# Finer synchronization around the phase boundary, LoRA staging, pad clears and the final projection loads, with a few side steps moved

A Trainium2 kernel in raw Bass for eight cores, reviewed for correctness before it was run.

## The reference

~~~python
import numpy as np
import jax
import jax.numpy as jnp
def _softmax(x, axis=-1):
    return jax.nn.softmax(x, axis=axis)
def _gelu(x):
    return jax.nn.gelu(x, approximate=True)
def _silu(x):
    return jax.nn.silu(x)
def _sigmoid(x):
    return jax.nn.sigmoid(x)
def _layernorm(x, axis=-1, eps=1e-5):
    m = jnp.mean(x, axis=axis, keepdims=True)
    v = jnp.var(x, axis=axis, keepdims=True)
    return (x - m) / jnp.sqrt(v + eps)
def _scatter_add(tgt, idx, src, axis=0):
    return tgt.at[idx].add(src)
def _segment_sum(src, seg, n):
    return jax.ops.segment_sum(src, seg, n)
kernel_name = 'mk_recurrent_d1_jaxref_4096_e75b58'
def setup_inputs(seed: int = 0):
    np.random.seed(seed)
    _w = jnp.asarray
    def _L0_attn_setup():
        import jax, jax.numpy as jnp
        import numpy as np
        HID = 4096
        H = 128
        P = 64
        N = 128
        G = 8
        K = 4
        CH = 128
        INTER = H * P
        CONV_DIM = INTER + 2 * G * N
        PROJ = INTER + CONV_DIM + H
        EPS = 1e-05
        def segsum(x):
            T = x.shape[-1]
            xe = jnp.repeat(x[..., None], T, axis=-1)
            strict = jnp.tril(jnp.ones((T, T), bool), -1)
            s = jnp.cumsum(jnp.where(strict, xe, 0.0), axis=-2)
            keep = jnp.tril(jnp.ones((T, T), bool), 0)
            return jnp.where(keep, s, -jnp.inf)
        def _mamba2(hidden_states, in_proj_w, conv_w, conv_b, dt_bias, A_log, D, norm_weight, out_proj_w):
            b, L, _ = hidden_states.shape
            nchunk = L // CH
            proj = hidden_states @ in_proj_w.T
            gate, hBC, dt = jnp.split(proj, [INTER, INTER + CONV_DIM], axis=-1)
            xp = jnp.pad(hBC.transpose(0, 2, 1), ((0, 0), (0, 0), (K - 1, 0)))
            xc = jax.lax.conv_general_dilated(xp, conv_w, (1,), 'VALID', feature_group_count=CONV_DIM, dimension_numbers=('NCW', 'OIW', 'NCW'))
            hBC = jax.nn.silu((xc + conv_b[None, :, None]).transpose(0, 2, 1))
            hs, Bx, Cx = jnp.split(hBC, [INTER, INTER + G * N], axis=-1)
            A = -jnp.exp(A_log)
            dt = jax.nn.softplus(dt + dt_bias)
            hs = hs.reshape(b, L, H, P)
            rep = H // G
            Bm = jnp.tile(Bx.reshape(b, L, G, N), (1, 1, rep, 1))
            Cm = jnp.tile(Cx.reshape(b, L, G, N), (1, 1, rep, 1))
            D_res = D[None, None, :, None] * hs
            X = (hs * dt[..., None]).reshape(b, nchunk, CH, H, P)
            A_dt = (A[None, None, :] * dt).reshape(b, nchunk, CH, H).transpose(0, 3, 1, 2)
            Bc = Bm.reshape(b, nchunk, CH, H, N)
            Cc = Cm.reshape(b, nchunk, CH, H, N)
            A_cs = jnp.cumsum(A_dt, axis=-1)
            Lmat = jnp.exp(segsum(A_dt))
            Gm = jnp.einsum('bclhn,bcshn->bclsh', Cc, Bc)
            M = Gm * Lmat.transpose(0, 2, 3, 4, 1)
            Y_diag = jnp.einsum('bclsh,bcshp->bclhp', M, X)
            decay_states = jnp.exp(A_cs[..., -1:] - A_cs)
            B_decay = Bc * decay_states.transpose(0, 2, 3, 1)[..., None]
            states = jnp.einsum('bclhn,bclhp->bchpn', B_decay, X)
            states = jnp.concatenate([jnp.zeros_like(states[:, :1]), states], axis=1)
            A_last = jnp.pad(A_cs[..., -1], ((0, 0), (0, 0), (1, 0)))
            decay_chunk = jnp.exp(segsum(A_last)).transpose(0, 3, 2, 1)
            new_states = jnp.einsum('bzjh,bzhpn->bjhpn', decay_chunk, states)
            prev_states = new_states[:, :-1]
            sdo = jnp.exp(A_cs).transpose(0, 2, 3, 1)
            Y_off = jnp.einsum('bclhn,bchpn->bclhp', Cc, prev_states) * sdo[..., None]
            y = (Y_diag + Y_off).reshape(b, L, H, P) + D_res
            scan_out = y.reshape(b, L, INTER)
            xg = scan_out * jax.nn.silu(gate)
            xr = xg.reshape(b, L, G, INTER // G)
            xr = xr * jax.lax.rsqrt(jnp.mean(xr * xr, axis=-1, keepdims=True) + EPS)
            normed = xr.reshape(b, L, INTER) * norm_weight
            return normed @ out_proj_w.T
        key = jax.random.key(seed)
        ks = jax.random.split(key, 6)
        b, L = (2, 2048)
        hidden_states = jax.random.normal(ks[0], (b, L, HID), jnp.float32)
        in_proj_w = jax.random.normal(ks[1], (PROJ, HID), jnp.float32) * HID ** (-0.5)
        conv_w = jax.random.normal(ks[2], (CONV_DIM, 1, K), jnp.float32) * 0.2
        conv_b = jax.random.normal(ks[3], (CONV_DIM,), jnp.float32) * 0.02
        dt_bias = jnp.ones((H,), jnp.float32)
        A_log = jnp.log(jnp.arange(1, H + 1, dtype=jnp.float32))
        D = jnp.ones((H,), jnp.float32)
        norm_weight = jnp.ones((INTER,), jnp.float32)
        out_proj_w = jax.random.normal(ks[4], (HID, INTER), jnp.float32) * INTER ** (-0.5)
        return dict(hidden_states=hidden_states, in_proj_w=in_proj_w, conv_w=conv_w, conv_b=conv_b, dt_bias=dt_bias, A_log=A_log, D=D, norm_weight=norm_weight, out_proj_w=out_proj_w)
    _L0_attn_in = _L0_attn_setup()
    def _L0_ffn_setup():
        import jax, jax.numpy as jnp
        import numpy as np
        IMAGE_START_POS = 34
        Q_START = IMAGE_START_POS + 576 + 1
        Q_END = -1
        LORA_ALPHA = 32
        LORA_RANK = 16
        SCALING = LORA_ALPHA / LORA_RANK
        key = jax.random.key(seed)
        ks = jax.random.split(key, 7)
        B_, S, D, O, E, R = (4, 2048, 4096, 4096, 8, LORA_RANK)
        s = 0.02
        return {'x': jax.random.normal(ks[0], (B_, S, D), jnp.float32), 'W': jax.random.normal(ks[1], (O, D), jnp.float32) * s, 'b': jax.random.normal(ks[2], (O,), jnp.float32) * s, 'A': jax.random.normal(ks[3], (E, R, D), jnp.float32) * s, 'B': jax.random.normal(ks[4], (E, O, R), jnp.float32) * s, 'router_W': jax.random.normal(ks[5], (E, D), jnp.float32) * s, 'router_b': jax.random.normal(ks[6], (E,), jnp.float32) * s}
    _L0_ffn_in = _L0_ffn_setup()
    _d = {
        "L0_attn_hidden_states": _L0_attn_in["hidden_states"],
        "L0_attn_in_proj_w": _L0_attn_in["in_proj_w"],
        "L0_attn_conv_w": _L0_attn_in["conv_w"],
        "L0_attn_conv_b": _L0_attn_in["conv_b"],
        "L0_attn_dt_bias": _L0_attn_in["dt_bias"],
        "L0_attn_A_log": _L0_attn_in["A_log"],
        "L0_attn_D": _L0_attn_in["D"],
        "L0_attn_norm_weight": _L0_attn_in["norm_weight"],
        "L0_attn_out_proj_w": _L0_attn_in["out_proj_w"],
        "L0_ffn_W": _L0_ffn_in["W"],
        "L0_ffn_b": _L0_ffn_in["b"],
        "L0_ffn_A": _L0_ffn_in["A"],
        "L0_ffn_B": _L0_ffn_in["B"],
        "L0_ffn_router_W": _L0_ffn_in["router_W"],
        "L0_ffn_router_b": _L0_ffn_in["router_b"],
    }
    _x0 = _d["L0_attn_hidden_states"]
    _d["L0_attn_hidden_states"] = jax.random.normal(jax.random.fold_in(jax.random.key(seed), 1), (4, 2048, 4096), dtype=_x0.dtype)
    del _x0
    return _d
def reference(L0_attn_hidden_states, L0_attn_in_proj_w, L0_attn_conv_w, L0_attn_conv_b, L0_attn_dt_bias, L0_attn_A_log, L0_attn_D, L0_attn_norm_weight, L0_attn_out_proj_w, L0_ffn_W, L0_ffn_b, L0_ffn_A, L0_ffn_B, L0_ffn_router_W, L0_ffn_router_b):
    def _L0_attn_ref(hidden_states, in_proj_w, conv_w, conv_b, dt_bias, A_log, D, norm_weight, out_proj_w):
        import jax, jax.numpy as jnp
        import numpy as np
        HID = 4096
        H = 128
        P = 64
        N = 128
        G = 8
        K = 4
        CH = 128
        INTER = H * P
        CONV_DIM = INTER + 2 * G * N
        PROJ = INTER + CONV_DIM + H
        EPS = 1e-05
        def segsum(x):
            T = x.shape[-1]
            xe = jnp.repeat(x[..., None], T, axis=-1)
            strict = jnp.tril(jnp.ones((T, T), bool), -1)
            s = jnp.cumsum(jnp.where(strict, xe, 0.0), axis=-2)
            keep = jnp.tril(jnp.ones((T, T), bool), 0)
            return jnp.where(keep, s, -jnp.inf)
        def _mamba2(hidden_states, in_proj_w, conv_w, conv_b, dt_bias, A_log, D, norm_weight, out_proj_w):
            b, L, _ = hidden_states.shape
            nchunk = L // CH
            proj = hidden_states @ in_proj_w.T
            gate, hBC, dt = jnp.split(proj, [INTER, INTER + CONV_DIM], axis=-1)
            xp = jnp.pad(hBC.transpose(0, 2, 1), ((0, 0), (0, 0), (K - 1, 0)))
            xc = jax.lax.conv_general_dilated(xp, conv_w, (1,), 'VALID', feature_group_count=CONV_DIM, dimension_numbers=('NCW', 'OIW', 'NCW'))
            hBC = jax.nn.silu((xc + conv_b[None, :, None]).transpose(0, 2, 1))
            hs, Bx, Cx = jnp.split(hBC, [INTER, INTER + G * N], axis=-1)
            A = -jnp.exp(A_log)
            dt = jax.nn.softplus(dt + dt_bias)
            hs = hs.reshape(b, L, H, P)
            rep = H // G
            Bm = jnp.tile(Bx.reshape(b, L, G, N), (1, 1, rep, 1))
            Cm = jnp.tile(Cx.reshape(b, L, G, N), (1, 1, rep, 1))
            D_res = D[None, None, :, None] * hs
            X = (hs * dt[..., None]).reshape(b, nchunk, CH, H, P)
            A_dt = (A[None, None, :] * dt).reshape(b, nchunk, CH, H).transpose(0, 3, 1, 2)
            Bc = Bm.reshape(b, nchunk, CH, H, N)
            Cc = Cm.reshape(b, nchunk, CH, H, N)
            A_cs = jnp.cumsum(A_dt, axis=-1)
            Lmat = jnp.exp(segsum(A_dt))
            Gm = jnp.einsum('bclhn,bcshn->bclsh', Cc, Bc)
            M = Gm * Lmat.transpose(0, 2, 3, 4, 1)
            Y_diag = jnp.einsum('bclsh,bcshp->bclhp', M, X)
            decay_states = jnp.exp(A_cs[..., -1:] - A_cs)
            B_decay = Bc * decay_states.transpose(0, 2, 3, 1)[..., None]
            states = jnp.einsum('bclhn,bclhp->bchpn', B_decay, X)
            states = jnp.concatenate([jnp.zeros_like(states[:, :1]), states], axis=1)
            A_last = jnp.pad(A_cs[..., -1], ((0, 0), (0, 0), (1, 0)))
            decay_chunk = jnp.exp(segsum(A_last)).transpose(0, 3, 2, 1)
            new_states = jnp.einsum('bzjh,bzhpn->bjhpn', decay_chunk, states)
            prev_states = new_states[:, :-1]
            sdo = jnp.exp(A_cs).transpose(0, 2, 3, 1)
            Y_off = jnp.einsum('bclhn,bchpn->bclhp', Cc, prev_states) * sdo[..., None]
            y = (Y_diag + Y_off).reshape(b, L, H, P) + D_res
            scan_out = y.reshape(b, L, INTER)
            xg = scan_out * jax.nn.silu(gate)
            xr = xg.reshape(b, L, G, INTER // G)
            xr = xr * jax.lax.rsqrt(jnp.mean(xr * xr, axis=-1, keepdims=True) + EPS)
            normed = xr.reshape(b, L, INTER) * norm_weight
            return normed @ out_proj_w.T
        return _mamba2(hidden_states, in_proj_w, conv_w, conv_b, dt_bias, A_log, D, norm_weight, out_proj_w)
    def _L0_ffn_ref(x, W, b, A, B, router_W, router_b):
        import jax, jax.numpy as jnp
        import numpy as np
        IMAGE_START_POS = 34
        Q_START = IMAGE_START_POS + 576 + 1
        Q_END = -1
        LORA_ALPHA = 32
        LORA_RANK = 16
        SCALING = LORA_ALPHA / LORA_RANK
        x_q = x[:, Q_START:Q_END, :]
        q = x_q.mean(axis=1)
        logits = q @ router_W.T + router_b
        routing = jax.nn.softmax(logits, axis=-1)
        base = x @ W.T + b
        t = jnp.einsum('bsd,erd->bser', x, A)
        lora = jnp.einsum('bser,eor,be->bso', t, B, routing) * SCALING
        return base + lora
    x = L0_attn_hidden_states
    xn = _layernorm(x, axis=-1)
    s = _L0_attn_ref(xn, L0_attn_in_proj_w, L0_attn_conv_w, L0_attn_conv_b, L0_attn_dt_bias, L0_attn_A_log, L0_attn_D, L0_attn_norm_weight, L0_attn_out_proj_w)
    g = _silu(_L0_ffn_ref(xn, L0_ffn_W, L0_ffn_b, L0_ffn_A, L0_ffn_B, L0_ffn_router_W, L0_ffn_router_b))
    x = x + s * g
    return x
~~~

## The kernel before

This version passed the check below.

Parts that the change does not touch are left out, as marked.

~~~python
import contextlib
import numpy as np
import ml_dtypes
import concourse.bass as bass
import concourse.mybir as mybir
from concourse.bass_utils import run_bass_kernel_spmd
F32 = mybir.dt.float32
BF16 = mybir.dt.bfloat16
AF = mybir.ActivationFunctionType
ALU = mybir.AluOpType
AX = mybir.AxisListType
HID = 4096
H = 128
G = 8
CH = 128
INTER = 8192
T = 1024
W = 1152
NCH = 8
NB = 64
EPS = 1e-5
SCALING = 2.0
QWIN = 1436.0
def look_back(b):
    return (0, 48, 64, 92, 100, 104, 104, 104)[b] if b < 8 else (116, 118, 120, 121)[min(b // 8, 4) - 1]
class Queue:
    def __init__(self, st, nc, name):
        self.name = name
        self.sem = st.enter_context(nc.semaphore("s_" + name))
        self.n = 0
        self.todo = []
        self.passed = {}
    def wait(self, *toks):
        for tok in toks:
            if tok is None:
# ... lines 36 to 40 left out
            self.todo.append(lambda e, s=sem, v=v: e.wait_ge(s, v))
    def op(self, fn, *toks):
        self.wait(*toks)
        self.n += 1
        self.todo.append(lambda e, f=fn, s=self.sem: f(e).then_inc(s, 1))
        return (self.sem, self.n)
    def mute(self, fn, *toks):
        self.wait(*toks)
        self.todo.append(lambda e, f=fn: f(e))
    def now(self):
        return (self.sem, self.n)
class Port:
    def __init__(self, st, nc, name):
        self.sem = st.enter_context(nc.semaphore("d_" + name))
        self.n = 0
    def go(self, q, out, in_, *toks):
        q.wait(*toks)
        self.n += 16
        q.todo.append(lambda e, o=out, i=in_, s=self.sem: e.dma_start(out=o, in_=i).then_inc(s, 16))
        return (self.sem, self.n)
    def now(self):
        return (self.sem, self.n)
def build_nc():
    nc = bass.Bass("TRN2", target_bir_lowering=False)
    def ext(name, shape, dt=F32):
        return nc.dram_tensor(name, shape, dt, kind="ExternalInput").ap()
    def scratch(name, shape, dt):
        return nc.dram_tensor(name, shape, dt, kind="Internal").ap()
# ... lines 69 to 92 left out
    outT = nc.dram_tensor("outT", [HID, T], F32, kind="ExternalOutput").ap()
# ... lines 94 to 107 left out
    with st:
        SY = Queue(st, nc, "sync")
        GP = Queue(st, nc, "gpsimd")
        PE = Queue(st, nc, "tensor")
        V = Queue(st, nc, "vector")
        A = Queue(st, nc, "scalar")
        PORTS = []
# ... lines 115 to 118 left out
        bank = [st.enter_context(nc.psum_tensor(f"bank{i}", [128, 512], F32)) for i in range(8)]
# ... lines 120 to 157 left out
        XZ = base + 6400
        assert top[0] <= XZ
        WZ = XZ + 32 * W * 2
        Z = WZ + 4 * 8192
# ... lines 162 to 205 left out
        FZ = Z + 16384
# ... lines 207 to 270 left out
        def product(i, c0, n, toks=(), extra=None):
# ... lines 272 to 274 left out
            wsb = wr[i % 4]
            PE.wait(w_ld[i], group_free[p], *toks)
            for k in range(32):
                last = k == 31 and extra is None
# ... lines 279 to 301 left out
        THIRDS = [(0, 384), (384, 384), (768, 384)]
# ... lines 303 to 305 left out
        CTHIRDS = [(125, 259), (384, 384), (768, 384)]
        HALVES = [(128, 512), (640, 512)]
        xt_free = [None, None, None]
        xh_free = [None, None]
        def stats(n, xb, ld):
            i = n % 2
            V.wait(ld, c_v)
            for j in range(8):
                s = V.op(lambda e, j=j: e.bn_stats(bst[i][:, j * 6:(j + 1) * 6],
# ... lines 315 to 329 left out
        def q_sum(i, s, col):
            PE.wait(s, i_ld)
            for k in range(32):
                f = lambda e, k=k, first=(qn[0] == 0): e.matmul(
# ... lines 334 to 348 left out
        def transpose_tile(ti, s):
            i = ti % 2
            PE.wait(s, i_ld)
            for kb in range(4):
                pbf = bank[2 + kb][:, :].bitcast(BF16)
                PE.wait(tr_free[kb])
                for j in range(8):
                    k = kb * 8 + j
# ... lines 357 to 361 left out
        dt_ev = []
        def take_dt(ci, pb, tok):
            t = A.op(lambda e: e.activation(dtr[:, ci * 384:(ci + 1) * 384], pb[:, 0:384], AF.Identity,
                                            bias=dtb_sb[:, 0:1]), tok, c_ld)
# ... lines 366 to 370 left out
        def take_hbc(cols, key, u, c00=None):
            c00 = cols[0][0] if c00 is None else c00
            def take(ci, pb, tok):
                c0, n = cols[ci]
                t = A.op(lambda e: e.activation(hb[u][:, 3 + c0 - c00:3 + c0 - c00 + n], pb[:, 0:n], AF.Copy),
# ... lines 376 to 380 left out
        later = []
        def first_piece(si, ci):
            cols, take = first[si]
            gen = product(si, *cols[ci], toks=tuple(tr_free))
# ... lines 385 to 432 left out
        def conv(cf, n, dst, ev, free, u=0, sh=0):
            w = convw_sb[:, cf * 4:cf * 4 + 4]
            src = hb[u]
            s = V.op(lambda e: e.tensor_scalar(cacc[:, 0:n], src[:, sh:sh + n], w[:, 0:1], None, ALU.mult),
                     ev, conv_free[0], pad[0], c_ld)
            for k in (1, 2, 3):
                s = V.op(lambda e, k=k: e.scalar_tensor_tensor(cacc[:, 0:n], src[:, sh + k:sh + k + n],
                                                               w[:, k:k + 1], cacc[:, 0:n],
                                                               ALU.mult, ALU.add), s)
            hb_free[u] = s
            s = A.op(lambda e: e.activation(dst, cacc[:, 0:n], AF.Silu, bias=convb_sb[:, cf:cf + 1]),
                     s, *free)
            conv_free[0] = s
            return s
        bf, cf_ = hsT
        own_ln = (xt_free[0], xt_free[1], xt_free[2])
        b_tok = [conv(64, W, bf[:, :], hb_ev["B0"], ())]
# ... lines 450 to 480 left out
        def tables(src, off, dst, neg, rdy):
            for hf in range(2):
                p = 3 + hf
                PE.wait(rdy, tb_free[hf], tr_free[hf + 1])
                for j in range(4):
                    c = hf * 4 + j
# ... lines 487 to 497 left out
        def window_flag():
# ... lines 499 to 504 left out
            fl["pe"] = tok
        pBt, pGt, pCt, ptl = port("Bt"), [port("Gt0"), port("Gt1")], port("Ct"), port("tl")
        bc = {"b": None, "g0": None, "g1": None, "c": None, "bt": tr_free[0], "b_pe": None, "bt_pe": None}
        bc["c"] = pCt.go(SY, scr_C[0], cf_[:, 0:T], c_tok[0])
        g_free = [tr_free[3], None]
        oth = list(range(1, 8))
        pending, loaded = [], [(10, 0, oth_ld)]
        def other_load():
# ... lines 513 to 516 left out
            loaded.append((10 + ti, xb, ld))
        def other_stats():
            n, xb, ld = loaded.pop(0)
            pending.append((n, xb, ld, stats(n, xb, ld)))
        def other_norm():
            n, xb, ld, s = pending.pop(0)
            s = normalize(n, xb, ld, s)
            pending.append((n, s))
        def other_sum():
            n, s = pending.pop(0)
            xh_free[n % 2] = q_sum(n % 2, s, 8 + n - 10)
        def b_tokens(g):
            pbf = bank[2][:, :].bitcast(BF16)
            PE.wait(b_tok[0], bc["bt"])
            for j in range(8):
                f = lambda e, j=j: e.transpose(pbf[:, j * 128:(j + 1) * 128], bf[:, j * 128:(j + 1) * 128],
                                               ident_sb[:, :])
                tok = PE.op(f) if j == 7 else PE.mute(f)
            bc["bt"] = V.op(lambda e: e.tensor_copy(btst[:, :], pbf), tok, bc["b"])
            bc["b"] = pBt.go(SY, scr_B[g], btst[:, :], bc["bt"])
        def g_products(g):
            PE.wait(c_tok[0], b_tok[0])
            for hf in range(2):
                p = 5 + hf
                PE.wait(g_free[hf])
                for j in range(4):
                    c = hf * 4 + j
# ... lines 544 to 547 left out
                g_free[hf] = V.op(lambda e, hf=hf, p=p: e.tensor_tensor(
                    gstg[hf][:, :].rearrange("s (c l) -> s c l", c=4),
                    bank[p][:, :].rearrange("s (c l) -> s c l", c=4),
                    cmask_sb[:, :].rearrange("s (o l) -> s o l", o=1).broadcast_to((128, 4, 128)),
                    ALU.mult), tok, bc["g%d" % hf])
                bc["g%d" % hf] = pGt[hf].go(SY, scr_G[g][:, hf * 512:(hf + 1) * 512], gstg[hf][:, :], g_free[hf])
            bc["b_pe"] = tok
        def router():
            s = V.op(lambda e: e.tensor_copy(q_sb[:, :], bank[7][:, 0:32]), PE.now())
            PE.wait(s, c_ld)
            for k in range(32):
                f = lambda e, k=k: e.matmul(bank[7][0:1, 64:72], q_sb[:, k:k + 1], rwt_sb[:, k * 8:(k + 1) * 8],
# ... lines 560 to 579 left out
        side = {}
        step = [0]
        def put(at_step, fn, *args):
            side.setdefault(at_step, []).append((fn, args))
        def run(gen):
            for _ in gen:
                for fn, args in side.pop(step[0], []):
                    fn(*args)
                step[0] += 1
        put(2, b_tokens, 0)
        put(5, g_products, 0)
        put(9, tables, dtr, 128, dtT, False, dt_tok)
        put(13, tables, acs, 128, nacs, True, acs_tok)
        put(5, decays)
        put(18, lambda: tables(dec, 0, decT, False, fl["dec"]))
        put(20, window_flag)
        for g in range(1, 8):
            s0 = 24 * (g - 1)
            put(s0 + 22, b_tokens, g)
            if g < 7:
                put(s0 + 34, g_products, g)
        put(6, other_stats)
        put(9, other_norm)
        put(17, other_sum)
        for j in range(7):
            put(22 if j == 0 else 6 + 20 * j, other_load)
            put(35 + 20 * j, other_stats)
            put(38 + 20 * j, other_norm)
            put(46 + 20 * j, other_sum)
        for j in range(8):
            put(30 + 12 * j, zero_state, j)
        put(167, router)
        put(173, g_products, 7)
        for g in range(1, 8):
            if g == 2:
                mains += [3, 4]
                group_free[3], group_free[4] = tb_free
            c0 = look_back(g)
            run(slab(ranges(c0), take_hbc(ranges(c0), "B%d" % g, 0, 0)))
            b_tok[0] = conv(64 + g, W - c0, bf[:, c0:W], hb_ev["B%d" % g], (bc["b_pe"],), 0, c0)
            run(slab(CTHIRDS, take_hbc(CTHIRDS, "C%d" % g, 1)))
            c_tok[0] = conv(72 + g, T, cf_[:, 0:T], hb_ev["C%d" % g], (bc["b_pe"], bc["c"]), 1, 3)
            bc["c"] = pCt.go(SY, scr_C[g], cf_[:, 0:T], c_tok[0])
        def take_lora(ci, pb, tok):
            t = A.op(lambda e: e.activation(hbc[:, ci * 512:(ci + 1) * 512], pb[:, :], AF.Copy), tok, hb_free[0])
            bc["t%d" % ci] = ptl.go(SY, scr_t[:, ci * 512:(ci + 1) * 512], hbc[:, ci * 512:(ci + 1) * 512], t)
            return t
        run(slab(HALVES, take_lora))
        assert not side
        del mains[2:]
        bc_all = [bc["b"], bc["g0"], bc["g1"], bc["c"], bc["t1"]]
        flag_tok = fl["tok"]
        first_part = [V.now(), A.now(), PE.now(), *bc_all, fl["eal"], acs_st, pz.now(), pxt[0].now(), pxt[1].now()]
        PE.wait(V.now())
        for q in (V, A, SY):
            q.wait(*first_part)
        FS, FG, FP, FV, FA = (Queue(st, nc, "f_" + n) for n in ("sync", "gpsimd", "tensor", "vector", "scalar"))
        last = [None]
        def step_of(q, fn):
            last[0] = q.op(fn, last[0])
        def move(p, q, out, in_):
            last[0] = p.go(q, out, in_, last[0])
        def run_of(fns):
            for fn in fns[:-1]:
                FP.mute(fn, last[0])
            step_of(FP, fns[-1])
        fx, fw, fe = Port(st, nc, "f_x"), Port(st, nc, "f_w"), Port(st, nc, "f_e")
        def slab_of(w):
            move(fw, FG, wF[:, :], w)
            run_of([lambda e, k=k: e.matmul(bank[0][:, 0:259], wF[:, k * 128:(k + 1) * 128],
                                            xnF[:, k * 259:(k + 1) * 259], start=(k == 0), stop=(k == 31),
                                            skip_group_check=True) for k in range(32)])
        def conv_of(cf):
            w = convw_sb[:, cf * 4:cf * 4 + 4]
            step_of(FA, lambda e: e.activation(hbF[:, :], bank[0][:, 0:259], AF.Copy))
            step_of(FV, lambda e: e.tensor_scalar(caF[:, :], hbF[:, 0:256], w[:, 0:1], None, ALU.mult))
            for k in (1, 2, 3):
                step_of(FV, lambda e, k=k: e.scalar_tensor_tensor(caF[:, :], hbF[:, k:k + 256], w[:, k:k + 1],
                                                                  caF[:, :], ALU.mult, ALU.add))
            step_of(FA, lambda e: e.activation(ftF[:, :], caF[:, :], AF.Silu, bias=convb_sb[:, cf:cf + 1]))
            run_of([lambda e, c=c: e.transpose(bank[2][:, :].bitcast(BF16)[:, c * 128:(c + 1) * 128],
                                               ftF[:, c * 128:(c + 1) * 128], ident_sb[:, :]) for c in range(2)])
        step_of(FV, lambda e: e.memset(sF[:, :], 0.0))
        step_of(FV, lambda e: e.memset(xnF3[:, :, 256:259], 0.0))
        for ps in range(4):
            step_of(FV, lambda e: e.tensor_copy(xnF3[:, :, 0:3], xnF3[:, :, 256:259]))
            for u in range(2):
                r0 = ps * 256 + u * 128
                move(fx, FS, xtF[:, :], x_oth[r0:r0 + 128, :])
                for j in range(8):
                    step_of(FV, lambda e, j=j: e.bn_stats(bst[0][:, j * 6:(j + 1) * 6],
                                                          xtF[:, j * 512:(j + 1) * 512]))
                step_of(FV, lambda e: e.bn_aggr(mv[0][:, :], bst[0][:, :]))
                step_of(FA, lambda e: e.activation(sd[0][:, 0:1], mv[0][:, 1:2], AF.Sqrt, bias=beps[:, 0:1]))
                step_of(FV, lambda e: e.reciprocal(sd[0][:, 1:2], sd[0][:, 0:1]))
                step_of(FV, lambda e: e.tensor_scalar(sd[0][:, 2:3], mv[0][:, 0:1], sd[0][:, 1:2], -1.0,
                                                      ALU.mult, ALU.mult))
                step_of(FA, lambda e: e.activation(xhF[:, :], xtF[:, :], AF.Identity, bias=sd[0][:, 2:3],
                                                   scale=sd[0][:, 1:2]))
                for kb in range(4):
                    run_of([lambda e, j=j, kb=kb: e.transpose(
                        bank[2][:, :].bitcast(BF16)[:, j * 128:(j + 1) * 128],
                        xhF[:, (kb * 8 + j) * 128:(kb * 8 + j + 1) * 128], ident_sb[:, :]) for j in range(8)])
                    step_of(FV, lambda e, kb=kb, u=u: e.tensor_copy(
                        xnF3[:, kb * 8:(kb + 1) * 8, 3 + u * 128:131 + u * 128],
                        bank[2][:, :].bitcast(BF16).rearrange("p (k t) -> p k t", k=8)))
            slab_of(w_in_s[144])
            step_of(FA, lambda e: e.activation(dtF[:, :], bank[0][:, 3:259], AF.Identity, bias=dtb_sb[:, 0:1]))
            step_of(FV, lambda e: e.scalar_tensor_tensor(dmF[:, :], dtF[:, :], -1.0, dtF[:, :], ALU.mult, ALU.min))
            step_of(FA, lambda e: e.activation(dmF[:, :], dmF[:, :], AF.Exp))
            step_of(FA, lambda e: e.activation(dmF[:, :], dmF[:, :], AF.Ln, bias=bone[:, 0:1]))
            step_of(FV, lambda e: e.scalar_tensor_tensor(dtF[:, :], dtF[:, :], 0.0, dmF[:, :], ALU.max, ALU.add))
            if ps == 3:
                move(fe, FS, pmF[:, :], pmask)
                step_of(FV, lambda e: e.tensor_tensor(dtF[:, 128:256], dtF[:, 128:256], pmF[:, :], ALU.mult))
            step_of(FV, lambda e: e.tensor_scalar(dmF[:, :], dtF[:, :], acol_sb[:, 0:1], None, ALU.mult))
            for c in range(2):
                step_of(FV, lambda e, c=c: e.tensor_tensor_scan(
                    asF[:, c * 128:(c + 1) * 128], ones_sb[:, :], dmF[:, c * 128:(c + 1) * 128], 0.0,
                    ALU.mult, ALU.add))
# ... lines 700 to 702 left out
                step_of(FA, lambda e, c=c: e.activation(elF[:, c:c + 1], asF[:, c * 128 + 127:c * 128 + 128], AF.Exp))
            step_of(FV, lambda e: e.tensor_tensor(deF[:, :], deF[:, :], dtF[:, :], ALU.mult))
            run_of([lambda e, c=c: e.transpose(bank[3][:, c * 128:(c + 1) * 128], deF[:, c * 128:(c + 1) * 128],
                                               identf_sb[:, :]) for c in range(2)])
            step_of(FV, lambda e: e.tensor_copy(dTF[:, :], bank[3][:, 0:256]))
            move(fe, FS, scr_elf, elF[:, :])
            move(fe, FS, ebF[:, :], scr_elf.rearrange("h c -> (h c)").rearrange("(o f) -> o f", o=1)
                 .broadcast_to((128, 256)))
            for g in range(8):
                slab_of(w_in_s[128 + g])
                conv_of(64 + g)
                step_of(FV, lambda e, g=g: e.tensor_copy(btF[:, g * 256:(g + 1) * 256],
                                                         bank[2][:, :].bitcast(BF16)[:, 0:256]))
            for b in range(NB):
                slab_of(w_in_s[64 + b])
                conv_of(b)
                step_of(FV, lambda e, b=b: e.tensor_tensor(
                    xdF[:, :].rearrange("s (c h p) -> s c h p", h=2, p=64),
                    bank[2][:, :].bitcast(BF16)[:, 0:256].rearrange("s (c h p) -> s c h p", h=2, p=64),
                    dTF[:, :].rearrange("s (c h o) -> s c h o", h=128, o=1)[:, :, 2 * b:2 * b + 2, :]
                    .broadcast_to((128, 2, 2, 64)), ALU.mult))
                run_of([lambda e, c=c, b=b: e.matmul(
                    bank[3][:, c * 128:(c + 1) * 128], btF[:, ((b % 8) * 2 + c) * 128:((b % 8) * 2 + c + 1) * 128],
                    xdF[:, c * 128:(c + 1) * 128], start=True, stop=True, skip_group_check=True) for c in range(2)])
                for c in range(2):
                    for h in range(2):
                        step_of(FV, lambda e, b=b, c=c, h=h: e.scalar_tensor_tensor(
                            sF[:, b * 128 + h * 64:b * 128 + h * 64 + 64], sF[:, b * 128 + h * 64:b * 128 + h * 64 + 64],
                            ebF[:, (2 * b + h) * 2 + c:(2 * b + h) * 2 + c + 1],
                            bank[3][:, c * 128 + h * 64:c * 128 + h * 64 + 64], ALU.mult, ALU.add))
        move(fe, FS, scr_eh.rearrange("o h -> (o h)").rearrange("(h o) -> h o", o=1), eh_sb[:, :])
        move(fe, FS, ehF[:, :], scr_eh.broadcast_to((128, 128)))
        step_of(FV, lambda e: e.tensor_tensor(
            sF[:, :].rearrange("n (h p) -> n h p", p=64), sF[:, :].rearrange("n (h p) -> n h p", p=64),
            ehF[:, :].rearrange("n (h o) -> n h o", o=1).broadcast_to((128, 128, 64)), ALU.mult))
        move(fe, FS, scr_n0, sF[:, :])
        for q in (FS, FG, FP, FV, FA):
            q.wait(last[0])
        def where_flagged(q, fq):
            q.wait(flag_tok)
            def body(e):
                r = e.value_load(flag[0:1, 0:1])
                with e.If(r > 0):
                    for f in fq.todo:
                        f(e)
            q.todo.append(body)
        z_st = pz.now()
        SY.wait(fl["eh"], z_st)
        for q, fq in ((SY, FS), (GP, FG), (PE, FP), (V, FV), (A, FA)):
            where_flagged(q, fq)
        for old in hsT:
            V.op(lambda e, old=old: e.memset(old[:, 0:121], 0.0))
        pad[0] = V.op(lambda e: e.memset(hbc[:, 0:124], 0.0))
        hb_free[0] = pad[0]
        plb = port("lbc")
        pg = [[port(f"gcb{i}{j}") for j in range(3)] for i in range(2)]
        pyg = [port("yg0"), port("yg1")]
        pnl = [port("nl0"), port("nl1")]
        pns = [port("ns0"), port("ns1")]
        pn0 = [port("n00"), port("n01")]
        hs_tok = [None] * NB
        gate_tok = [[None, None] for _ in range(NB)]
        tk = {"y_pe": [None, None], "csdo": None, "em_v": None, "hs_use": [None, None], "gate_use": [None, None],
              "xt_free": None, "st_free": [group_free[3], group_free[4]], "y_free": [None, None], "stb": [None, None],
              "sq_v": None, "acc_pe": None, "yg_a": [None, None], "yg_st": {}, "norm_st": {}, "rstd": None,
              "rstd_use": None, "acc": None, "gcb_use": [None, None], "ss_free": None, "stt_a": [None, None],
              "lbc_ld": None}
        gcb_ld = {}
        def issue_gcb(b):
            i, g = b % 2, b % 8
            gcb_ld[b] = [pg[i][j].go(SY, gcb[i][j][:, :], src[g], tk["gcb_use"][i])
                         for j, src in enumerate((scr_G, scr_C, scr_B))]
            gcb_ld[b].append(pn0[i].go(SY, n0[i][:, :], scr_n0[:, b * 128:(b + 1) * 128], z_st, tk["gcb_use"][i]))
        def issue_lbc(b):
            tk["lbc_ld"] = plb.go(SY, lbc[:, :], scr_acs[2 * b:2 * b + 2, :].rearrange("h t -> (h t)")
                                  .rearrange("(o f) -> o f", o=1).broadcast_to((128, 2048)), tk["csdo"])
        def main_block(b):
            c0 = look_back(b)
            cols = ranges(c0)
            yield from slab(cols, take_hbc(cols, b, 0, 0))
            hs_tok[b] = conv(b, W - c0, hsT[b % 2][:, c0:W], hb_ev[b], (tk["hs_use"][b % 2],), 0, c0)
            def take_gate(ci, pb, tok):
                t = A.op(lambda e: e.activation(gsil[b % 2][:, ci * 512:(ci + 1) * 512], pb[:, :], AF.Silu),
                         tok, tk["gate_use"][b % 2])
                gate_tok[b][ci] = t
                return t
            yield from slab(HALVES, take_gate)
        def side_exp(b):
            V.wait(tk["lbc_ld"], *tk["y_pe"], *tk["stt_a"])
            for h in range(2):
                for c in range(8):
# ... lines 794 to 800 left out
        def side_x(b, part):
            i = b % 2
            pbf = bank[2][:, :].bitcast(BF16)
            lo, n = (0, 5) if part == 0 else (5, 4)
            PE.wait(hs_tok[b], tk["xt_free"])
            for j in range(n):
                f = lambda e, j=j: e.transpose(pbf[:, j * 128:(j + 1) * 128],
                                               hsT[i][:, (lo + j) * 128:(lo + j + 1) * 128], ident_sb[:, :])
                tok = PE.op(f) if j == n - 1 else PE.mute(f)
            def scaled(dst, d0, m, src0, tab):
# ... lines 811 to 815 left out
            if part == 0:
                t1 = V.op(scaled(xdec, 0, 5, 0, decT), tok, *tk["y_pe"])
                t2_ = V.op(scaled(xdt, 0, 4, 1, dtT))
            else:
                t1 = V.op(scaled(xdec, 5, 3, 0, decT), tok)
                t2_ = V.op(scaled(xdt, 4, 4, 0, dtT))
            tk["xt_free"] = t2_
            tk["xdec%d" % part] = t1
            tk["xdt%d" % part] = t2_
        def side_states(b, part):
            i = b % 2
            PE.wait(tk["xdec1"], gcb_ld[b][2], tk["st_free"][part])
            for j in range(4):
                c = part * 4 + j
# ... lines 830 to 832 left out
                tok = PE.op(f) if j == 3 else PE.mute(f)
            V.wait(tok, tk["stt_a"][part], tk["e0"])
            for j in range(4):
                k = part * 4 + j
# ... lines 837 to 850 left out
            tk["stb"][part] = A.op(lambda e: e.activation(
                stb[:, part * 512:(part + 1) * 512], stt[:, part * 512:(part + 1) * 512], AF.Copy),
                s, *tk["y_pe"])
            tk["stt_a"][part] = tk["stb"][part]
# ... lines 855 to 865 left out
        def side_y(b, part):
            pb = bank[5 + part]
            PE.wait(tk["em_v"], tk["csdo"], tk["xdt%d" % part], tk["stb"][part], tk["y_free"][part])
            for j in range(4):
                c = part * 4 + j
# ... lines 871 to 889 left out
        def side_post(b, part):
            i = b % 2
            pb = bank[5 + part]
            s = V.op(lambda e: e.scalar_tensor_tensor(
                y1[:, :], hsT[i][:, 128 + part * 512:128 + (part + 1) * 512], d_sb[:, b:b + 1], pb[:, :],
                ALU.mult, ALU.add), tk["y_pe"][part], tk["y1_v"] if "y1_v" in tk else None)
            tk["y_free"][part] = s
            tk["hs_use"][i] = s
            s = V.op(lambda e: e.tensor_tensor(yg[part][:, :], y1[:, :], gsil[i][:, part * 512:(part + 1) * 512],
                                               ALU.mult), s, gate_tok[b][part], pyg[part].now(), tk["yg_a"][part])
            tk["y1_v"] = s
            tk["gate_use"][i] = s
# ... lines 902 to 910 left out
            tk["yg_a"][part] = t
        def side_ss(part):
            pb = bank[7]
            tok = PE.op(lambda e: e.matmul(pb[:, :], ones_sb[:, :], acc[:, part * 512:(part + 1) * 512],
# ... lines 915 to 922 left out
        def norm_load(b):
            i = b % 2
            tk["nl%d" % i] = pnl[i].go(SY, nb[i][:, :], scr_y[b], tk["yg_st"][(b, 0)], tk["yg_st"][(b, 1)],
                                       pns[i].now())
        def side_norm(b):
            i = b % 2
# ... lines 929 to 931 left out
            tk["rstd_use"] = s
            tk["norm_st"][b] = pns[i].go(SY, scr_n[b], nb[i][:, :], s)
        step[0] = 0
        SPB = 20
        for b in range(NB):
            s0 = (b + 1) * SPB
            put(s0 - 18, issue_gcb, b)
            put(s0 - 11, issue_lbc, b)
            put(s0 + 0, side_exp, b)
            put(s0 + 0, side_x, b, 0)
            put(s0 + 2, side_x, b, 1)
            put(s0 + 4, side_states, b, 0)
            put(s0 + 5, side_states, b, 1)
            put(s0 + 5, side_m, b)
            put(s0 + 13, side_y, b, 0)
            put(s0 + 13, side_y, b, 1)
            put(s0 + 13, side_post, b, 0)
            put(s0 + 15, side_post, b, 1)
        for r in range(8):
            s0 = (8 * r + 9) * SPB
            put(s0 + 1, side_ss, 0)
            put(s0 + 3, side_ss, 1)
            for c in range(8):
                gap = SPB if r < 7 else 4
                put(s0 + gap * c + (4 if r < 7 else 10), norm_load, 8 * r + c)
                put(s0 + gap * c + 16, side_norm, 8 * r + c)
        def lora_load():
            tk["t1"] = ptl.go(SY, t1[:, :], scr_t, bc["t1"], tk["gcb_use"][0])
        def lora_scale():
            tk["t2"] = V.op(lambda e: e.tensor_scalar(t2[:, :], t1[:, :], rc_sb[:, 0:1], None, ALU.mult),
                            tk["t1"], rt["rc_ld"])
        put(63 * SPB + 14, lora_load)
        put(63 * SPB + 19, lora_scale)
        gate_st = {}
        pgst = [port(f"gst{i}") for i in range(4)]
        pbfl = port("bfl")
        def lora_weights():
            tk["bfl"] = pbfl.go(GP, bfl[:, :], b_flat, *first_part)
        put(40 * SPB, lora_weights)
        def ffn():
            for o in range(32):
                def extra(pb, ci, o=o):
                    return PE.op(lambda e: e.matmul(pb[:, :], bfl[:, o * 128:(o + 1) * 128],
                                                    t2[:, ci * 512:(ci + 1) * 512], start=False, stop=True,
                                                    skip_group_check=True), tk["bfl"], tk["t2"])
                def take(ci, pb, tok, o=o):
                    j = (2 * o + ci) % 4
                    t = A.op(lambda e: e.activation(gst[j][:, :], pb[:, :], AF.Silu, bias=fb_sb[:, o:o + 1]),
                             tok, pgst[j].now(), tk["gcb_use"][0])
                    gate_st[(o, ci)] = pgst[j].go(A, scr_gg[o][:, ci * 512:(ci + 1) * 512], gst[j][:, :], t)
                    return t
                yield from slab(HALVES, take, extra=extra)
# ... lines 984 to 986 left out
        NP = 9
        p1 = [port(f"nr1{j}") for j in range(3)]
        p2 = [port(f"nr2{j}") for j in range(4)]
        p3 = port("nr3")
        pwo = [port(f"wo{i}") for i in range(3)]
        wo_ld = {}
        n1, n2 = [], []
        nslab = len(slabs)
        for _ in ffn():
            for fn, args in side.pop(step[0], []):
                fn(*args)
            step[0] += 1
            if not started and not side:
                started = True
                zone_done = [V.now(), A.now(), PE.now(), *tk["norm_st"].values()]
                for j in range(3):
                    n1.append(p1[j].go(SY, nr1[:, j * NP * T:(j + 1) * NP * T].rearrange("p (k t) -> p k t", k=NP),
                                       scr_n[j * NP:(j + 1) * NP].rearrange("k p t -> p k t"), *zone_done))
                wo_ld[0] = pwo[0].go(GP, wo[0][:, :], w_out_s[0], *zone_done)
            if 1 not in wo_ld and len(w_free) == nslab - 2:
                wo_ld[1] = pwo[1].go(GP, wo[1][:, :], w_out_s[1], w_free[nslab - 3], w_free[nslab - 4])
        ffn_done = [PE.now(), V.now(), A.now(), *gate_st.values()]
        for j in range(4):
            n2.append(p2[j].go(SY, nr2[:, j * NP * T:(j + 1) * NP * T].rearrange("p (k t) -> p k t", k=NP),
                               scr_n[NR1 + j * NP:NR1 + (j + 1) * NP].rearrange("k p t -> p k t"), *ffn_done))
        n3 = p3.go(SY, nr3[:, :], scr_n[63], *ffn_done)
        wo_ld[2] = pwo[2].go(GP, wo[2][:, :], w_out_s[2], *ffn_done)
        pgl = [port("gl0"), port("gl1")]
        pxo = [port("xo0"), port("xo1")]
        pob = [port("ob0"), port("ob1")]
        def nrm(k, c0, n):
            if k < NR1:
                return nr1[:, k * T + c0:k * T + c0 + n]
            if k < 63:
                return nr2[:, (k - NR1) * T + c0:(k - NR1) * T + c0 + n]
            return nr3[:, c0:c0 + n]
        bank_free = {p: ffn_done for p in range(8)}
        gl_ld, xo_ld = {}, {}
        ob_v = {}
        def fetch(o):
            i = o % 2
            gl_ld[o] = pgl[i].go(SY, gl[i][:, :], scr_gg[o], *(ob_v.get(o - 2, ffn_done)))
            xo_ld[o] = pxo[i].go(SY, ob[i][:, :], xt_own[o * 128:(o + 1) * 128, :],
                                 *(ob_v.get(o - 2, ffn_done)), pob[i].now())
        fetch(0)
        fetch(1)
        def part(o, hf, p, ks, wait):
            pb = bank[p]
            PE.wait(wo_ld[o], *wait)
            tok = None
            for k in ks:
                if k % NP == 0:
                    PE.wait((n1 + n2 + [n3])[k // NP])
                f = lambda e, k=k: e.matmul(pb[:, :], wo[o % 3][:, k * 128:(k + 1) * 128], nrm(k, hf * 512, 512),
                                            start=(k == 0), stop=(k == 63), skip_group_check=True)
                if k == 63:
                    tok = PE.op(f)
                else:
                    PE.mute(f)
            return tok
        tmp_free = [None]
        def finish_part(o, hf, p, tok):
            i = o % 2
            sl = slice(hf * 512, (hf + 1) * 512)
            s = V.op(lambda e: e.tensor_tensor(tmpo[:, :], bank[p][:, :], gl[i][:, sl], ALU.mult),
                     tok, gl_ld[o], tmp_free[0])
            bank_free[p] = [s]
            s = V.op(lambda e: e.tensor_tensor(ob[i][:, sl], ob[i][:, sl], tmpo[:, :], ALU.add), s, xo_ld[o])
            tmp_free[0] = s
            if hf == 1:
                ob_v[o] = [s]
                pob[i].go(SY, outT[o * 128:(o + 1) * 128, :], ob[i][:, :], s)
        tmpo = at("tmpo", 512, F32, Z + 92160)
        early = {}
        for o in range(3):
            for hf in range(2):
                p = 2 * o + hf
                part(o, hf, p, range(0, NR1), bank_free[p])
                early[(o, hf)] = p
        for j in (0, 1):
            for (o, hf), p in early.items():
                if o < 2:
                    part(o, hf, p, range(NR1 + j * NP, NR1 + (j + 1) * NP), [])
        for o in range(32):
            for hf in range(2):
                if o < 3:
                    p = early[(o, hf)]
                    tok = part(o, hf, p, range(NR1 + 2 * NP if o < 2 else NR1, 64), [])
                else:
                    p = (2 * o + hf) % 8
                    tok = part(o, hf, p, range(64), bank_free[p])
                finish_part(o, hf, p, tok)
            if o + 3 < 32:
                wo_ld[o + 3] = pwo[o % 3].go(GP, wo[o % 3][:, :], w_out_s[o + 3], tok)
            if o + 2 < 32:
                fetch(o + 2)
        SY.wait(*[p.now() for p in PORTS], V.now(), A.now(), PE.now())
        blk = st.enter_context(nc.Block())
        @blk.sync
        def _(eng):
            for f in SY.todo:
                f(eng)
        @blk.gpsimd
        def _(eng):
            for f in GP.todo:
                f(eng)
        @blk.tensor
# ... lines 1094 to 1105 left out
def stage_inputs(inputs, n_cores=8):
# ... lines 1107 to 1113 left out
    D = np.asarray(inputs["L0_attn_D"], f32)
# ... lines 1115 to 1130 left out
    shared = {
        "w_in_s": tiles(w_in[rows], 145, 32),
        "w_out_s": tiles(w_out[:, chans], 32, 64),
        "w_ffn_s": tiles(ffn_W, 32, 32),
        "a_s": tiles(ffn_A.reshape(128, HID), 1, 32)[0],
# ... lines 1136 to 1185 left out
~~~

## The change

The change removes stalls at phase boundaries. The LoRA activations are staged in `hbc1`, so clearing the pads and the first main block need not wait for their store. The pad clears move ahead of the flagged branch and are repeated at its end. At the end of the FFN, the `nr2` loads and the first 27 blocks of `wo[2]` start as soon as the tensor engine is finished; the rest of `wo[2]` is held back until two `nr2` pieces have landed, so the data needed first gets the bandwidth. Several side steps move slightly later so that their inputs are ready when the tensor engine reaches them.

~~~diff
--- before.py
+++ after.py
@@ -597,19 +597,19 @@
             s0 = 24 * (g - 1)
             put(s0 + 22, b_tokens, g)
             if g < 7:
                 put(s0 + 34, g_products, g)
-        put(6, other_stats)
-        put(9, other_norm)
-        put(17, other_sum)
+        put(8, other_stats)
+        put(10, other_norm)
+        put(19, other_sum)
         for j in range(7):
             put(22 if j == 0 else 6 + 20 * j, other_load)
             put(35 + 20 * j, other_stats)
             put(38 + 20 * j, other_norm)
-            put(46 + 20 * j, other_sum)
+            put(48 + 20 * j, other_sum)
         for j in range(8):
             put(30 + 12 * j, zero_state, j)
-        put(167, router)
+        put(169, router)
         put(173, g_products, 7)
         for g in range(1, 8):
             if g == 2:
                 mains += [3, 4]
@@ -620,20 +620,27 @@
             run(slab(CTHIRDS, take_hbc(CTHIRDS, "C%d" % g, 1)))
             c_tok[0] = conv(72 + g, T, cf_[:, 0:T], hb_ev["C%d" % g], (bc["b_pe"], bc["c"]), 1, 3)
             bc["c"] = pCt.go(SY, scr_C[g], cf_[:, 0:T], c_tok[0])
         def take_lora(ci, pb, tok):
-            t = A.op(lambda e: e.activation(hbc[:, ci * 512:(ci + 1) * 512], pb[:, :], AF.Copy), tok, hb_free[0])
-            bc["t%d" % ci] = ptl.go(SY, scr_t[:, ci * 512:(ci + 1) * 512], hbc[:, ci * 512:(ci + 1) * 512], t)
+            t = A.op(lambda e: e.activation(hbc1[:, ci * 512:(ci + 1) * 512], pb[:, :], AF.Copy), tok, hb_free[1])
+            bc["t%d" % ci] = ptl.go(SY, scr_t[:, ci * 512:(ci + 1) * 512], hbc1[:, ci * 512:(ci + 1) * 512], t)
             return t
         run(slab(HALVES, take_lora))
         assert not side
         del mains[2:]
-        bc_all = [bc["b"], bc["g0"], bc["g1"], bc["c"], bc["t1"]]
+        bc_all = [bc["b"], bc["g0"], bc["g1"], bc["c"]]
         flag_tok = fl["tok"]
         first_part = [V.now(), A.now(), PE.now(), *bc_all, fl["eal"], acs_st, pz.now(), pxt[0].now(), pxt[1].now()]
         PE.wait(V.now())
         for q in (V, A, SY):
             q.wait(*first_part)
+        SY.wait(bc["t1"])
+        def pads(op):
+            for old in hsT:
+                op(lambda e, old=old: e.memset(old[:, 0:121], 0.0))
+            op(lambda e: e.memset(hbc[:, 0:124], 0.0))
+        pads(V.op)
+        pad[0] = hb_free[0] = V.now()
         FS, FG, FP, FV, FA = (Queue(st, nc, "f_" + n) for n in ("sync", "gpsimd", "tensor", "vector", "scalar"))
         last = [None]
         def step_of(q, fn):
             last[0] = q.op(fn, last[0])
@@ -658,8 +665,9 @@
                                                                   caF[:, :], ALU.mult, ALU.add))
             step_of(FA, lambda e: e.activation(ftF[:, :], caF[:, :], AF.Silu, bias=convb_sb[:, cf:cf + 1]))
             run_of([lambda e, c=c: e.transpose(bank[2][:, :].bitcast(BF16)[:, c * 128:(c + 1) * 128],
                                                ftF[:, c * 128:(c + 1) * 128], ident_sb[:, :]) for c in range(2)])
+        FV.wait(bc["t1"], pad[0])
         step_of(FV, lambda e: e.memset(sF[:, :], 0.0))
         step_of(FV, lambda e: e.memset(xnF3[:, :, 256:259], 0.0))
         for ps in range(4):
             step_of(FV, lambda e: e.tensor_copy(xnF3[:, :, 0:3], xnF3[:, :, 256:259]))
@@ -735,8 +743,9 @@
         step_of(FV, lambda e: e.tensor_tensor(
             sF[:, :].rearrange("n (h p) -> n h p", p=64), sF[:, :].rearrange("n (h p) -> n h p", p=64),
             ehF[:, :].rearrange("n (h o) -> n h o", o=1).broadcast_to((128, 128, 64)), ALU.mult))
         move(fe, FS, scr_n0, sF[:, :])
+        pads(lambda fn: step_of(FV, fn))
         for q in (FS, FG, FP, FV, FA):
             q.wait(last[0])
         def where_flagged(q, fq):
             q.wait(flag_tok)
@@ -749,12 +758,8 @@
         z_st = pz.now()
         SY.wait(fl["eh"], z_st)
         for q, fq in ((SY, FS), (GP, FG), (PE, FP), (V, FV), (A, FA)):
             where_flagged(q, fq)
-        for old in hsT:
-            V.op(lambda e, old=old: e.memset(old[:, 0:121], 0.0))
-        pad[0] = V.op(lambda e: e.memset(hbc[:, 0:124], 0.0))
-        hb_free[0] = pad[0]
         plb = port("lbc")
         pg = [[port(f"gcb{i}{j}") for j in range(3)] for i in range(2)]
         pyg = [port("yg0"), port("yg1")]
         pnl = [port("nl0"), port("nl1")]
@@ -949,9 +954,9 @@
             put(s0 + 15, side_post, b, 1)
         for r in range(8):
             s0 = (8 * r + 9) * SPB
             put(s0 + 1, side_ss, 0)
-            put(s0 + 3, side_ss, 1)
+            put(s0 + 5, side_ss, 1)
             for c in range(8):
                 gap = SPB if r < 7 else 4
                 put(s0 + gap * c + (4 if r < 7 else 10), norm_load, 8 * r + c)
                 put(s0 + gap * c + 16, side_norm, 8 * r + c)
@@ -1004,14 +1009,15 @@
                                        scr_n[j * NP:(j + 1) * NP].rearrange("k p t -> p k t"), *zone_done))
                 wo_ld[0] = pwo[0].go(GP, wo[0][:, :], w_out_s[0], *zone_done)
             if 1 not in wo_ld and len(w_free) == nslab - 2:
                 wo_ld[1] = pwo[1].go(GP, wo[1][:, :], w_out_s[1], w_free[nslab - 3], w_free[nslab - 4])
-        ffn_done = [PE.now(), V.now(), A.now(), *gate_st.values()]
+        ffn_pe = PE.now()
+        ffn_done = [ffn_pe, V.now(), A.now(), *gate_st.values()]
         for j in range(4):
             n2.append(p2[j].go(SY, nr2[:, j * NP * T:(j + 1) * NP * T].rearrange("p (k t) -> p k t", k=NP),
-                               scr_n[NR1 + j * NP:NR1 + (j + 1) * NP].rearrange("k p t -> p k t"), *ffn_done))
+                               scr_n[NR1 + j * NP:NR1 + (j + 1) * NP].rearrange("k p t -> p k t"), ffn_pe))
         n3 = p3.go(SY, nr3[:, :], scr_n[63], *ffn_done)
-        wo_ld[2] = pwo[2].go(GP, wo[2][:, :], w_out_s[2], *ffn_done)
+        wo_ld[2] = pwo[2].go(GP, wo[2][:, 0:NR1 * 128], w_out_s[2][:, 0:NR1 * 128], ffn_pe)
         pgl = [port("gl0"), port("gl1")]
         pxo = [port("xo0"), port("xo1")]
         pob = [port("ob0"), port("ob1")]
         def nrm(k, c0, n):
@@ -1062,8 +1068,9 @@
             for hf in range(2):
                 p = 2 * o + hf
                 part(o, hf, p, range(0, NR1), bank_free[p])
                 early[(o, hf)] = p
+        wo_ld[2] = pwo[2].go(GP, wo[2][:, NR1 * 128:], w_out_s[2][:, NR1 * 128:], n2[1])
         for j in (0, 1):
             for (o, hf), p in early.items():
                 if o < 2:
                     part(o, hf, p, range(NR1 + j * NP, NR1 + (j + 1) * NP), [])
~~~

## The check

The check is the build for the chip, then a run in the instruction-level simulator with its race detector on. The run must end, and the outputs must be finite and agree with the reference within bounds. The ways it can end:

A. it passes
B. a data race: two accesses to the same memory (SBUF, PSUM or DRAM) that nothing orders, a PSUM bank conflict among them
C. a semaphore race: a wait that different increments can meet, or an increment or clear that is not ordered with a wait and can change what the wait sees
D. deadlock or hang: instructions wait on each other for ever, whether the build finds the cycle, the simulator stops, or the run times out
E. NaN or inf turns up in an output or on the way
F. wrong values: finite, but they differ from the reference by more than the check allows
G. a read of memory that was never written or still holds another tile's data, or an access out of bounds
H. the build refuses the kernel: no space, an operand or instruction that the hardware rules do not allow, or a check of the builder such as low-precision accumulation
I. the chip stops the program with an error

## The review, before the run

**Least trusted: the split load of `wo[2]`.** Both halves now use one port, `pwo[2]`. The first is `pwo[2].go(GP, wo[2][:, 0:NR1 * 128], ..., ffn_pe)`, whose token is (sem, 16). The second is `pwo[2].go(GP, wo[2][:, NR1 * 128:], ..., n2[1])`, whose token is (sem, 32).

Between them in program order, the early `part(2, hf, ...)` calls run `PE.wait(wo_ld[o])` with value 16.

What orders the second transfer after the first, or after that wait? GP waits only for `n2[1]`, a load issued by SY on `p2[1]`. That token says nothing about the first half of `wo[2]` or about PE's progress. Being issued from the same queue does not help: the Trainium skill's DMA page says two DMAs through one engine are not ordered in completion.

Each transfer raises the semaphore in sixteen pieces. Sixteen can therefore be reached by a mix of both halves while part of `wo[2][:, 0:3456]` is still missing. The same page describes this fault and asks for one semaphore per transfer in flight.

By timing the first half (about 0.88 MB) should land before `n2[1]`, since each `nr2` piece is about 2.4 MB. The values would probably be right, but a race detector judges order, not luck.

Elsewhere in the visible code, a port is reused only after its last transfer has been waited for, or only its final total is waited on. `p1` and `p2` have one port per load. The later `pwo[o % 3].go(..., tok)` waits for PE's consumption. `ptl` carries two stores, but only the total of 32 is used.

**`nr2` loads on `ffn_pe`.** `nr2` is 4·9·1024·2 = 73728 bytes, which equals the `32 * W * 2` zone at `XZ`. That suggests it lies over the normalized input, which PE reads as the moving operand. The DRAM source `scr_n` is safe, because SY already waited for every `norm_st` through `zone_done`.

**First half of `wo[2]` on `ffn_pe`.** `wo[1]` waits on two `w_free` tokens, so `wo[2]` very likely covers the other two ring slots, which only PE reads. The early parts use k < 27, which is within the first half. The final part waits for 32.

**LoRA staging.** The A write to `hbc1` waits for `hb_free[1]`, the last V read by the final C conv. CTHIRDS reaches column 1030, so 1024 columns fit. `lora_load` still waits for `bc["t1"]`.

Dropping t1 from `first_part` leaves V and A unordered with that store. SY and FV still wait for it, and the V side work begins with `lbc_ld`, issued by SY after t1. An early A tile such as `gsil` lying over `hbc1` would race; the layout lines are not shown.

**Pads.** V has waited for A, PE and `bc["c"]` before `pads(V.op)`. `hbc` no longer feeds a store. In the flagged branch FV waits for `pad[0]`; the repeated clears join the `last` chain, and every F queue waits for its end. A's first write waits for `hb_free[0]`.

**Moved side steps.** The pending list stays FIFO: stats 8, norm 10, sum 19; then 35, 38, 48. The last sum is at 168 and the router at 169. With about four yields per product the first phase has 176 steps, so `assert not side` holds. `other_norm` for n+2 still comes after the sum for n.

`side_ss(1)` at s0+5 precedes the next writer of `acc` at s0+13 and the first norm at s0+16.

**Deadlock.** Every wait names a token issued earlier in program order, so no cycle appears. Numerics and shapes are unchanged.

Chances: A 21%, B 9%, C 62%, D 1%, E 1%, F 2%, G 2%, H 2%, I 0%.
Forecast: C.

## The result

The version failed with a semaphore race.

~~~text
SemaphoreRace: PE (I-33787) waits for semaphore $161 d_wo2 >= 16, which can be met by Pool (I-2758) (incremented it to 16) and also by Pool (I-2760) (incremented it to 32): on hardware the wait may pass after either.
~~~

## The repair

A later version passed the same check. Against the failing version:

~~~diff
--- before.py
+++ after.py
@@ -1063,19 +1063,19 @@
                 ob_v[o] = [s]
                 pob[i].go(SY, outT[o * 128:(o + 1) * 128, :], ob[i][:, :], s)
         tmpo = at("tmpo", 512, F32, Z + 92160)
         early = {}
         for o in range(3):
             for hf in range(2):
                 p = 2 * o + hf
                 part(o, hf, p, range(0, NR1), bank_free[p])
                 early[(o, hf)] = p
-        wo_ld[2] = pwo[2].go(GP, wo[2][:, NR1 * 128:], w_out_s[2][:, NR1 * 128:], n2[1])
+        wo_ld[2] = port("wo2r").go(GP, wo[2][:, NR1 * 128:], w_out_s[2][:, NR1 * 128:], n2[1])
         for j in (0, 1):
             for (o, hf), p in early.items():
                 if o < 2:
                     part(o, hf, p, range(NR1 + j * NP, NR1 + (j + 1) * NP), [])
         for o in range(32):
             for hf in range(2):
                 if o < 3:
                     p = early[(o, hf)]
                     tok = part(o, hf, p, range(NR1 + 2 * NP if o < 2 else NR1, 64), [])
~~~

## Why

**The fault.** The change splits the load of `wo[2]` in two and sends both halves through one port, so both raise one semaphore. The first half is `wo_ld[2] = pwo[2].go(GP, wo[2][:, 0:NR1 * 128], w_out_s[2][:, 0:NR1 * 128], ffn_pe)`. `Port.go` adds 16 to `self.n`, and this is the port's first transfer, so the token is `d_wo2` at 16.

The early loop then calls `part(2, hf, p, range(0, NR1), ...)`. Its `PE.wait(wo_ld[o], *wait)` asks for `d_wo2 >= 16`. Only after that loop does the code replace the token with `wo_ld[2] = pwo[2].go(GP, wo[2][:, NR1 * 128:], w_out_s[2][:, NR1 * 128:], n2[1])`, which is `d_wo2` at 32.

Program order in Python is not order on the machine. GP issues the second half once `n2[1]` is met. That token belongs to a load that SY issues on `p2[1]` after `ffn_pe`. It does not show that the first half has landed, nor that PE has passed its wait for 16.

Both transfers can therefore be in flight while PE waits for 16. The message names this: the wait "can be met by Pool (I-2758) (incremented it to 16) and also by Pool (I-2760) (incremented it to 32)". These fit the two halves, the only two `pwo[2]` transfers that can be pending at that wait.

The version before had no such pair. There `wo[2]` was one transfer to 16. The next on that port is issued at `o == 2` for `w_out_s[5]` and carries `tok`, the end of PE's work on `wo[2]`. PE's wait for 16 therefore came before the semaphore could go on to 32.

**The repair.** The single changed line gives the second half its own port, `port("wo2r")`. Now only the first half can bring `d_wo2` to 16 before PE's early wait, so that wait means that `wo[2][:, 0:NR1 * 128]` has landed.

The final `part(2, ...)` runs k from 27 to 63 and waits for the new token, which covers the columns it reads. PE has already waited for the first half in the early calls. The next use of `pwo[2]`, for `w_out_s[5]`, still comes after `tok`, so its step to 32 is ordered behind PE's wait.

This is a cure, because it gives each wait one possible cause. It is not just a quieter form of the same order. The overlap that the split was meant to gain is kept.

An alternative is to add the first half's token to the second `go`, so that GP waits for it before issuing. Then too `d_wo2` cannot reach 16 before the first half has landed. It does not by itself order PE's wait for 16 ahead of the step to 32, so the checker might still object. It was not run.

**What had nothing to do with it.** The repaired version keeps every other line of the change and passed. The `hbc1` staging, the moved pad clears, the `nr2` loads on `ffn_pe` and the moved side steps therefore did not fail this check.

**What is not settled.** The check stopped at the semaphore, so no run shows whether the failing version would have computed wrong values.

## On a chip

It could do harm on a chip: the Trainium skill's page "DMA: Bandwidth & Descriptors" reports stale data when two DMAs in flight share a semaphore, because early engine completions of the second fill the count for the first. Here PE could then multiply by columns of `wo[2]` that have not landed. By size it looks unlikely, since the second half starts only after `n2[1]`, a transfer of about 2.4 MB against about 0.88 MB for the first half, and no chip run is shown.

## The review in hindsight

The review was right, in cause and in letter. The step that decided it was asking what orders the second `pwo[2].go` after the first or after PE's wait, and answering that `n2[1]` "says nothing about the first half of `wo[2]` or about PE's progress". It put the values 16 and 32 on the two tokens and placed the early `part(2, hf, ...)` wait between them, which is the pair the tool reported.

It also kept the timing argument apart from the ordering argument: it said the values would probably be right and still forecast the failure. Its open doubt about a tile lying over `hbc1` rested on layout lines that are left out, and the repaired version passed with that part unchanged.

## What to carry to other kernels

When one load is split into pieces, unless only the final total is waited on, give each piece that can be in flight at the same time its own semaphore, or make the later piece wait until every consumer has passed the earlier wait. A token from a transfer on a different queue, issued by an engine that has not waited for this one directly or through other waits, orders nothing about this one, however much later it usually arrives. For every wait at a value, list the increments that can be pending at that moment. If a later transfer on the same semaphore is among them, and nothing orders it after the counted transfers or after that wait, the wait does not tell which data has landed.
